# A change to a kernel

A Trainium2 kernel in Tile for eight cores. Each change is traced through the code before it is run; then its result is given, and at the end why.

## The inputs

From the reference program:

~~~python
kernel_name = 'mk_adj_resnorm_d2_adj_512_022de6'
def setup_float32(seed: int = 0):
    np.random.seed(seed)
    _w = jnp.asarray
    def _rec_inputs():
        import jax
        import jax.numpy as jnp
        _gk = jax.random.key(0)
        x = -0.0002928 + 1 * jax.random.normal(jax.random.fold_in(_gk, 1), (32, 512, 512), jnp.float32)
        _w = (1.0 + jnp.arange(512, dtype=jnp.float32)) ** -0.5
        _w = _w / _w.mean()
        _pij = jnp.clip(0.03125 * _w[:, None] * _w[None, :], 0.0, 1.0)
        _a = jax.random.uniform(jax.random.fold_in(_gk, 2), (512, 512)) < _pij
        _a = jnp.logical_or(_a, jnp.eye(512, dtype=bool))
        _af = _a.astype(jnp.float32)
        adj = _af
        return x, adj
    x, adj = _rec_inputs()
    def _L0_gnn_setup():
        import jax, jax.numpy as jnp
        import numpy as np
        B, N, D = (4, 2048, 512)
        H, HD = (8, 64)
        key = jax.random.key(0)
        ks = jax.random.split(key, 6)
        x = jax.random.normal(ks[0], (B, N, D), dtype=jnp.float32)
        adj = (jax.random.uniform(ks[1], (N, N)) < 0.1).astype(jnp.float32)
        adj = jnp.maximum(adj, jnp.eye(N, dtype=jnp.float32))
        s = 0.02
        Wq = jax.random.normal(ks[2], (D, H * HD), dtype=jnp.float32) * s
        Wk = jax.random.normal(ks[3], (D, H * HD), dtype=jnp.float32) * s
        Wv = jax.random.normal(ks[4], (D, H * HD), dtype=jnp.float32) * s
        bq = jnp.zeros((H * HD,), dtype=jnp.float32)
        bk = jnp.zeros((H * HD,), dtype=jnp.float32)
        bv = jnp.zeros((H * HD,), dtype=jnp.float32)
        return {'x': x, 'adj': adj, 'Wq': Wq, 'bq': bq, 'Wk': Wk, 'bk': bk, 'Wv': Wv, 'bv': bv}
    _L0_gnn_all = _L0_gnn_setup()
    _L0_gnn_in = {k: v for k, v in _L0_gnn_all.items() if k in ('Wq', 'bq', 'Wk', 'bk', 'Wv', 'bv', )}
    del _L0_gnn_all
    def _L1_gnn_setup():
        import jax, jax.numpy as jnp
        import numpy as np
        B, N, F_IN, F_OUT = (16, 2048, 512, 512)
        key = jax.random.key(0)
        k1, k2, k3 = jax.random.split(key, 3)
        x = jax.random.normal(k1, (B, N, F_IN), dtype=jnp.float32)
        adj = jax.random.uniform(k2, (N, N), dtype=jnp.float32)
        bound = np.sqrt(6.0 / F_OUT)
        weight = jax.random.uniform(k3, (F_IN, F_OUT), dtype=jnp.float32, minval=-bound, maxval=bound)
        bias = jnp.zeros((F_OUT,), dtype=jnp.float32)
        return {'x': x, 'adj': adj, 'weight': weight, 'bias': bias}
    _L1_gnn_all = _L1_gnn_setup()
    _L1_gnn_in = {k: v for k, v in _L1_gnn_all.items() if k in ('weight', 'bias', )}
    del _L1_gnn_all
    return {
        "x": x,
        "adj": adj,
        "L0_gnn_Wq": _L0_gnn_in["Wq"],
        "L0_gnn_bq": _L0_gnn_in["bq"],
        "L0_gnn_Wk": _L0_gnn_in["Wk"],
        "L0_gnn_bk": _L0_gnn_in["bk"],
        "L0_gnn_Wv": _L0_gnn_in["Wv"],
        "L0_gnn_bv": _L0_gnn_in["bv"],
        "L1_gnn_weight": _L1_gnn_in["weight"],
        "L1_gnn_bias": _L1_gnn_in["bias"],
    }
def setup_inputs():
    return {k: jnp.asarray(v).astype(jnp.bfloat16) for k, v in setup_float32(0).items()}
~~~

## The kernel

This version passes the check below.

~~~python
import concourse.bass as bass
import concourse.tile as tile
from concourse import mybir
from concourse.libnrt import get_dma_mask_from_physical, logical_to_physical_core_id, PhysicalAddress
from concourse.kernels.custom_comms.mesh import tile_mesh_allgather_device
from concourse.masks import make_identity
BF = mybir.dt.bfloat16
F32 = mybir.dt.float32
ALU = mybir.AluOpType
ACTF = mybir.ActivationFunctionType
ET = mybir.EngineType
NB = 4
NT = 4
NC = 4
H = 8
HD = 64
POOL_MASKS = (0, 2, 4, 10, 13)
POOL_MASKS_LAST = (0, 2, 4, 9, 11)
RZ_LO, RZ_HI = 1e-15, 1e12
def input_shard_spec():
    return {"x": (("core_a", "core_b", "hbm"), None, None)}
def rank0_route(arm):
    lead = arm.logical - arm.logical % 8
    phys = logical_to_physical_core_id(lead, arm.node_id_4)
    pa = PhysicalAddress.from_phys(phys, node_id=arm.node_id_4)
    return phys, pa
def kernel(tc, ins, outs):
    nc = tc.nc
    out = outs[0]
    x, adj = ins["x"], ins["adj"]
    groups = [list(range(8))]
    from contextlib import ExitStack
    with ExitStack() as st:
        const = st.enter_context(tc.sbuf_pool(name="const", bufs=1))
        io = st.enter_context(tc.sbuf_pool(name="io", bufs=2))
        work = st.enter_context(tc.sbuf_pool(name="work", bufs=2))
        pp = st.enter_context(tc.sbuf_pool(name="pp", bufs=6))
        fbp = st.enter_context(tc.sbuf_pool(name="fbp", bufs=2))
        small = st.enter_context(tc.sbuf_pool(name="small", bufs=8))
        ps_s = st.enter_context(tc.psum_pool(name="ps_s", bufs=2))
        ps_o = st.enter_context(tc.psum_pool(name="ps_o", bufs=2))
        ps_p = st.enter_context(tc.psum_pool(name="ps_p", bufs=2))
        dram = st.enter_context(tc.tile_pool(name="dram", bufs=1, space=bass.MemoryType.DRAM))
        xs = [const.tile([128, NT, 512], BF, name=f"x{b}") for b in range(NB)]
        def xr(b):
            return x[b].rearrange("(t p) c -> p t c", t=NT)
        wt = {n: const.tile([128, NC, 512], BF, name=n) for n in
              ("L0_gnn_Wq", "L0_gnn_Wk", "L0_gnn_Wv", "L1_gnn_weight")}
        def load_w(name, eng):
            eng.dma_start(out=wt[name][:], in_=ins[name].rearrange("(k p) o -> p k o", p=128))
        adj_sb = const.tile([128, NT, 512], BF, name="adj_sb")
        bqk = const.tile([128, 2, NC], BF, name="bqk")
        bqk_f = const.tile([128, 2, NC], F32, name="bqk_f")
        bv_b = const.tile([128, 512], BF, name="bv_b")
        bg_b = const.tile([128, 512], BF, name="bg_b")
        ident = const.tile([128, 128], BF, name="ident")
        warm = const.tile([128, 512], BF, name="warm")
        mhalf = const.tile([128, NT], F32, name="mhalf")
        maskT = const.tile([128, NT, 512], BF, name="maskT")
        anT = const.tile([128, NT, 512], BF, name="anT")
        negm = const.tile([128, NT, 512], BF, name="negm")
        deg = const.tile([128, NT], F32, name="deg")
        dinv = const.tile([128, NT], F32, name="dinv")
        dpos = const.tile([128, NT], F32, name="dpos")
        diag = const.tile([128, NT, 128], BF, name="diag")
        rz_all = const.tile([128, NB, 4, 2, 4], F32, name="rz_all")
        actw = const.tile([128, 1], F32, name="actw")
        eps = const.tile([128, 1], F32, name="eps")
        vs = []
        for i in range(2):
            v = const.tile([128, NT, H, HD + 1], BF, name=f"v{i}")
            vs.append(v)
        okc = const.tile([128, 128], F32, name="okc")
        flag = const.tile([128, 2], F32, name="flag")
        flag_all = const.tile([128, 8, 2], F32, name="flag_all")
        cnt = const.tile([128, 1], F32, name="cnt")
        flag_sum = const.tile([128, 1], F32, name="flag_sum")
        ones = const.tile([128, 1], F32, name="ones")
        ones_sq = const.tile([128, 128], BF, name="ones_sq")
        dinv_row = const.tile([128, 512], BF, name="dinv_row")
        bad_i = const.tile([1, 1], mybir.dt.int32, name="bad_i")
        recv = [dram.tile([8, 128, NT * 512], BF, name=f"recv{b}") for b in range(2)]
        chunks = [(2, 0, 2), (2, 2, 4)] + [(3, t, t + 1) for t in range(NT)]
        recv_l = [const.tile([128, 7, (hi - lo) * 512], BF, name=f"recv_l{b}_{lo}") for b, lo, hi in chunks]
        fb_in = dram.tile([128, NB * NT * 512], BF, name="fb_in")
        fb_out = dram.tile([8, 128, NB * NT * 512], BF, name="fb_out")
        man = tc.manual_schedule(engines={ET.PE, ET.Activation, ET.DVE, ET.Pool, ET.SP})
        man.__enter__()
        nc.vector.memset(warm[:], 0.0)
        nc.vector.memset(mhalf[:], -0.5)
        nc.vector.memset(actw[:], 1.0)
        nc.vector.memset(eps[:], 1e-5)
        nc.vector.memset(ones[:], 1.0)
        nc.gpsimd.memset(ones_sq[:], 1.0)
        xT0 = work.tile([128, NC, 512], BF, name="xT")
        nc.sync.dma_start_transpose(out=xT0[:], in_=x[0])
        def load_w_cols(name, eng, lo, hi):
            eng.dma_start(out=wt[name][:, :, lo:hi], in_=ins[name].rearrange("(k p) o -> p k o", p=128)[:, :, lo:hi])
        load_w_cols("L0_gnn_Wq", nc.sync, 0, 256)
        load_w_cols("L0_gnn_Wk", nc.scalar, 0, 256)
        nc.sync.dma_start(out=bqk[:, 0, :], in_=ins["L0_gnn_bq"].rearrange("(k p) -> p k", p=128))
        nc.scalar.dma_start(out=bqk[:, 1, :], in_=ins["L0_gnn_bk"].rearrange("(k p) -> p k", p=128))
        make_identity(nc, ident[:])
        nc.scalar.preload_act_table_set("natural_log_exp_and_others")
        adj_r = adj.rearrange("(t p) m -> p t m", t=NT)
        load_w("L0_gnn_Wv", nc.sync)
        nc.sync.dma_start(out=bv_b[:], in_=ins["L0_gnn_bv"][:].partition_broadcast(128))
        nc.sync.dma_start_transpose(out=anT[:], in_=adj[:, :])
        load_w_cols("L0_gnn_Wq", nc.sync, 256, 512)
        load_w_cols("L0_gnn_Wk", nc.sync, 256, 512)
        nc.sync.dma_start(out=adj_sb[:], in_=adj_r)
        nc.sync.dma_start(out=xs[0][:], in_=xr(0))
        for i in range(2):
            nc.gpsimd.memset(vs[i][:, :, :, HD:HD + 1], 1.0)
        nc.sync.dma_start(out=xs[1][:], in_=xr(1))
        nc.sync.dma_start(out=bg_b[:], in_=ins["L1_gnn_bias"][:].partition_broadcast(128))
        load_w("L1_gnn_weight", nc.sync)
        nc.sync.dma_start(out=xs[2][:], in_=xr(2))
        nc.sync.dma_start(out=xs[3][:], in_=xr(3))
        pw = ps_p.tile([128, 512], F32, name="pw", tag="p")
        for i in range(11):
            nc.tensor.matmul(pw[:], warm[:, 0:128], warm[:], start=True, stop=True)
        S = [dict() for _ in range(NB)]
        def adj_deg(t):
            nc.vector.tensor_reduce(out=deg[:, t:t + 1], in_=adj_sb[:, t, :], axis=mybir.AxisListType.X, op=ALU.add)
        def adj_stats():
            nc.vector.tensor_scalar(out=dpos[:], in0=deg[:], scalar1=0.0, scalar2=None, op0=ALU.is_gt)
            nc.vector.tensor_scalar(out=dinv[:], in0=deg[:], scalar1=1e-30, scalar2=None, op0=ALU.max)
            nc.gpsimd.tensor_tensor(out=dinv[:], in0=dinv[:], in1=mhalf[:], op=ALU.pow)
            nc.vector.tensor_tensor(out=dinv[:], in0=dinv[:], in1=dpos[:], op=ALU.mult)
            for t in range(NT):
                nc.gpsimd.tensor_scalar(out=diag[:, t, :], in0=ident[:], scalar1=dinv[:, t:t + 1], scalar2=None, op0=ALU.mult)
        def adj_src(t, m):
            return adj_sb[:, t, m * 128:(m + 1) * 128]
        def mask_unit(m):
            nc.vector.tensor_scalar(out=maskT[:, m, :], in0=anT[:, m, :], scalar1=0.0, scalar2=None, op0=ALU.not_equal)
        def dinv_row_unit():
            pt = ps_p.tile([128, 512], F32, name="ptA", tag="p")
            nc.tensor.matmul(pt[:], ones_sq[:], diag[:].rearrange("p t q -> p (t q)"), start=True, stop=True)
            nc.scalar.copy(dinv_row[:], pt[:])
        def an_scale(m):
            nc.vector.scalar_tensor_tensor(out=anT[:, m, :], in0=anT[:, m, :], scalar=dinv[:, m:m + 1], in1=dinv_row[:],
                                           op0=ALU.mult, op1=ALU.mult)
        def xT_unit(b, c2):
            d = S[b]
            if c2 == 0:
                d["xT"] = work.tile([128, NC, 512], BF, name="xT")
            pt = ps_p.tile([128, 2, 512], BF, name="ptx", tag="p")
            for t in range(NT):
                for c in range(2):
                    nc.tensor.transpose(pt[:, c, t * 128:(t + 1) * 128], xs[b][:, t, (2 * c2 + c) * 128:(2 * c2 + c + 1) * 128], ident[:])
            if b == 0 and c2 == 0:
                nc.scalar.copy(d["xT"][:, 0:2, :], pt[:])
            else:
                nc.vector.tensor_copy(d["xT"][:, 2 * c2:2 * c2 + 2, :], pt[:])
        def xT_dma(b):
            xT = S[b]["xT"] = work.tile([128, NC, 512], BF, name="xT")
            nc.sync.dma_start_transpose(out=xT[:], in_=x[b])
        def qk_unit(b, which, m):
            d = S[b]
            w = wt["L0_gnn_Wq" if which == 0 else "L0_gnn_Wk"]
            if "qT" not in d:
                d["qT"] = work.tile([128, NC, 512], BF, name="qT")
                d["kT"] = work.tile([128, NC, 512], BF, name="kT")
            dst = d["qT" if which == 0 else "kT"]
            pt = ps_p.tile([128, 512], F32, name="ptq", tag="p")
            for c in range(NC):
                nc.tensor.matmul(pt[:], w[:, c, m * 128:(m + 1) * 128], d["xT"][:, c, :], start=(c == 0), stop=(c == NC - 1))
            nc.scalar.activation(dst[:, m, :], pt[:], ACTF.Identity, bias=bqk_f[:, which, m:m + 1])
        def v_unit(b, t):
            d = S[b]
            d["v"] = vs[b % 2]
            pt = ps_p.tile([128, 512], F32, name="ptv", tag="p")
            for c in range(NC):
                nc.tensor.matmul(pt[:], d["xT"][:, c, t * 128:(t + 1) * 128], wt["L0_gnn_Wv"][:, c, :], start=(c == 0), stop=(c == NC - 1))
            nc.vector.tensor_tensor(out=d["v"][:, t, :, 0:HD], in0=pt[:].rearrange("p (h e) -> p h e", h=H),
                                    in1=bv_b[:].rearrange("p (h e) -> p h e", h=H), op=ALU.add)
        def row_stats(mv, src):
            stats = small.tile([128, 6], F32, name="stats")
            nc.vector.bn_stats(out=stats[:], in_=src)
            nc.vector.bn_aggr(out=mv, in_=stats[:])
        def rstd(mv, lo, hi):
            n = hi - lo
            lv = small.tile([128, NT], F32, name="lv")
            rs = small.tile([128, NT], F32, name="rs")
            nc.scalar.activation(lv[:, 0:n], mv[:, lo:hi, 1], ACTF.Ln, bias=eps[:])
            nc.scalar.activation(rs[:, 0:n], lv[:, 0:n], ACTF.Exp, scale=-0.5)
            return rs
        def masked_in_psum(k):
            return k >= 16 * NB - 4
        def negm_unit(m):
            nc.vector.tensor_scalar(out=negm[:, m, :], in0=maskT[:, m, :], scalar1=1.0, scalar2=1e30, op0=ALU.subtract, op1=ALU.mult)
        def emit_s(k):
            b, r = divmod(k, 16)
            pair, j = divmod(r, NT)
            d = S[b]
            s = d[("s", r)] = ps_s.tile([128, 2, 512], F32, name="s")
            if masked_in_psum(k):
                for hh in range(2):
                    nc.tensor.matmul(s[:, hh, :], ident[:], negm[:, j, :], start=True, stop=False)
            for hh in range(2):
                lo = hh * 64
                nc.tensor.matmul(s[:, hh, :], d["kT"][lo:lo + 64, pair, j * 128:(j + 1) * 128],
                                 d["qT"][lo:lo + 64, pair, :], start=not masked_in_psum(k), stop=True)
        def emit_exp(k):
            b, r = divmod(k, 16)
            p = S[b][("p", r)] = pp.tile([128, 2, 512], BF, name="p")
            nc.scalar.activation(p[:], S[b].pop(("s", r))[:], ACTF.Exp, scale=0.125)
        def emit_mask(k):
            if masked_in_psum(k):
                return
            b, r = divmod(k, 16)
            j = r % NT
            p = S[b][("p", r)]
            eng = nc.gpsimd if r in (POOL_MASKS if b + 1 < NB else POOL_MASKS_LAST) else nc.vector
            eng.tensor_tensor(out=p[:], in0=p[:], in1=maskT[:, j:j + 1, :].to_broadcast([128, 2, 512]), op=ALU.mult)
        def emit_av(k):
            b, r = divmod(k, 16)
            pair, j = divmod(r, NT)
            d = S[b]
            p = d.pop(("p", r))
            if j == 0:
                d["o"] = [ps_o.tile([128, 2, 2, HD + 1], F32, name="o") for _ in range(2)]
            for half in range(2):
                for ib in range(2):
                    i = half * 2 + ib
                    for hh in range(2):
                        nc.tensor.matmul(d["o"][half][:, ib, hh, :], p[:, hh, i * 128:(i + 1) * 128],
                                         d["v"][:, j, 2 * pair + hh, :],
                                         start=(j == 0 and ib == 0 and hh == 0), stop=(j == NT - 1 and ib == 1 and hh == 1))
        def norm(b, pair, half):
            d = S[b]
            if pair == 0 and half == 0:
                d["r"] = work.tile([128, NT, 512], BF, name="r")
                d["st1"] = small.tile([128, NT, 4, 6], F32, name="st1", bufs=2)
            o = d["o"][half]
            rz = rz_all[:, b, pair, half, :].rearrange("p (i h o) -> p i h o", i=2, h=2)
            nc.vector.reciprocal(rz, o[:, :, :, HD:HD + 1])
            dst = d["r"][:, 2 * half:2 * half + 2, pair * 128:(pair + 1) * 128].rearrange("p i (h e) -> p i h e", h=2)
            nc.vector.tensor_tensor(out=dst, in0=o[:, :, :, 0:HD], in1=rz.to_broadcast([128, 2, 2, HD]), op=ALU.mult)
        def ln1_add(b, pair, eng, lo=0, hi=NT):
            r = S[b]["r"][:, lo:hi, pair * 128:(pair + 1) * 128]
            eng.tensor_tensor(out=r, in0=r, in1=xs[b][:, lo:hi, pair * 128:(pair + 1) * 128], op=ALU.add)
        def ln1_stats(b, pair, lo=0, hi=NT):
            d = S[b]
            for t in range(lo, hi):
                nc.vector.bn_stats(out=d["st1"][:, t, pair, :], in_=d["r"][:, t, pair * 128:(pair + 1) * 128])
        def ln1_aggr(b, lo, hi):
            d = S[b]
            if lo == 0:
                d["x1"] = work.tile([128, NT, 512], BF, name="x1", bufs=1)
                d["x1b"] = work.tile([128, NT, 512], BF, name="x1b")
                d["mv1"] = small.tile([128, NT, 2], F32, name="mv1")
            for t in range(lo, hi):
                nc.vector.bn_aggr(out=d["mv1"][:, t, :], in_=d["st1"][:, t, :, :])
            d[("rs1", lo)] = rstd(d["mv1"], lo, hi)
        def ln1_norm(b, lo, hi):
            d = S[b]
            off = lo if ("rs1", lo) in d else 0
            rs = d[("rs1", off)]
            for t in range(lo, hi):
                nc.vector.tensor_scalar(out=d["x1"][:, t, :], in0=d["r"][:, t, :], scalar1=d["mv1"][:, t, 0:1],
                                        scalar2=rs[:, t - off:t - off + 1], op0=ALU.subtract, op1=ALU.mult)
                nc.gpsimd.tensor_tensor(out=d["x1b"][:, t, :], in0=d["x1"][:, t, :], in1=bg_b[:], op=ALU.add)
        def g1(b, k):
            d = S[b]
            if k == 0:
                d["uT"] = work.tile([128, NC, 512], BF, name="uT", bufs=1)
            pt = ps_p.tile([128, 512], F32, name="ptu", tag="p")
            for m in range(NT):
                nc.tensor.matmul(pt[:], d["x1"][:, m, k * 128:(k + 1) * 128], anT[:, m, :], start=(m == 0), stop=(m == NT - 1))
            nc.scalar.copy(d["uT"][:, k, :], pt[:])
        def g2_mm(b, t):
            d = S[b]
            if t == 0:
                d["y"] = io.tile([128, NT, 512], BF, name="yout")
                d["yt"] = work.tile([128, NT, 512], BF, name="yt", bufs=1)
                d["mv2"] = small.tile([128, NT, 2], F32, name="mv2")
            pt = d[("g2", t)] = ps_p.tile([128, 512], F32, name="pty", tag="p")
            for k in range(NC):
                nc.tensor.matmul(pt[:], d["uT"][:, k, t * 128:(t + 1) * 128], wt["L1_gnn_weight"][:, k, :], start=(k == 0), stop=(k == NC - 1))
        def g2_evac(b, t):
            d = S[b]
            y = d["yt"][:, t, :]
            nc.vector.tensor_tensor(out=y, in0=d.pop(("g2", t))[:], in1=d["x1b"][:, t, :], op=ALU.add)
            row_stats(d["mv2"][:, t, :], y)
        def g2_res(b, t):
            d = S[b]
            pt = d[("g2", t)] = ps_p.tile([128, 512], F32, name="pty", tag="p")
            nc.tensor.matmul(pt[:], ident[:], d["x1b"][:, t, :], start=True, stop=False)
            for k in range(NC):
                nc.tensor.matmul(pt[:], d["uT"][:, k, t * 128:(t + 1) * 128], wt["L1_gnn_weight"][:, k, :], start=False, stop=(k == NC - 1))
        def g2_res_stats(b, t):
            d = S[b]
            row_stats(d["mv2"][:, t, :], d[("g2", t)][:])
        def g2_res_prep(b, lo, hi):
            d = S[b]
            mv = d["mv2"]
            rs = rstd(mv, lo, hi)
            n = hi - lo
            nm = small.tile([128, 2, 2], F32, name="nm2")
            nc.scalar.activation(nm[:, 0, 0:n], mv[:, lo:hi, 0], ACTF.Identity, scale=-1.0)
            for t in range(lo, hi):
                nc.scalar.activation(nm[:, 1, t - lo:t - lo + 1], nm[:, 0, t - lo:t - lo + 1], ACTF.Identity, scale=rs[:, t - lo:t - lo + 1])
                d[("sb2", t)] = rs[:, t - lo:t - lo + 1], nm[:, 1, t - lo:t - lo + 1]
        def g2_res_norm(b, t):
            d = S[b]
            scale, bias = d.pop(("sb2", t))
            nc.scalar.activation(d["y"][:, t, :], d.pop(("g2", t))[:], ACTF.Identity, scale=scale, bias=bias)
        def g2(b, t):
            g2_mm(b, t)
            g2_evac(b, t)
        def ln2_rstd(b, lo, hi):
            d = S[b]
            rs = rstd(d["mv2"], lo, hi)
            nm = small.tile([128, NT], F32, name="nm")
            nc.vector.scalar_tensor_tensor(out=nm[:, 0:hi - lo], in0=d["mv2"][:, lo:hi, 0], scalar=-1.0, in1=rs[:, 0:hi - lo],
                                           op0=ALU.mult, op1=ALU.mult)
            d[("rs2", lo)] = (rs, nm)
        def ln2_norm(b, lo, hi, eng=None):
            d = S[b]
            rs, nm = d.pop(("rs2", lo))
            for t in range(lo, hi):
                if eng is None:
                    nc.scalar.activation(d["y"][:, t, :], d["yt"][:, t, :], ACTF.Identity, scale=rs[:, t - lo:t - lo + 1],
                                         bias=nm[:, t - lo:t - lo + 1])
                else:
                    eng.tensor_scalar(out=d["y"][:, t, :], in0=d["yt"][:, t, :], scalar1=d["mv2"][:, t, 0:1],
                                      scalar2=rs[:, t - lo:t - lo + 1], op0=ALU.subtract, op1=ALU.mult)
        def all_inc(arm, phys0):
            return sum(get_dma_mask_from_physical(logical_to_physical_core_id(arm.logical + r, arm.node_id_4), phys0).bit_count()
                       for r in range(1, 8))
        def send(b):
            yf = S[b]["y"][:].rearrange("p t c -> p (t c)")
            for arm in tc.SwitchCoreId([ET.Pool], n=256):
                rank = arm.logical % 8
                phys0, pa0 = rank0_route(arm)
                if rank == 0:
                    if b == 0:
                        cc.wait_entry_barrier(synchronizes=[])
                    cc.wait_inc(cc.sems[b], all_inc(arm, phys0), acquire=[recv[b][:]])
                else:
                    cc.remote_dma(recv[b][rank], yf, remote_sem=cc.sems[b], pid=pa0.pnc, routing_id=pa0.rid,
                                  dma_engine_mask=get_dma_mask_from_physical(int(arm) % 128, phys0))
            for arm in tc.SwitchCoreId([ET.SP], n=256):
                if arm.logical % 8 == 0:
                    nc.sync.dma_start(out=out[b].rearrange("(t p) c -> p t c", t=NT), in_=S[b]["y"][:])
                    for r in range(1, 8):
                        nc.sync.dma_start(out=out[r * NB + b].rearrange("(t p) c -> p t c", t=NT),
                                          in_=recv[b][r].rearrange("p (t c) -> p t c", t=NT))
        def send_chunk(b, lo, hi):
            c = chunks.index((b, lo, hi))
            sem = cc.sems[2 + c]
            y = S[b]["y"][:, lo:hi, :].rearrange("p t c -> p (t c)")
            for arm in tc.SwitchCoreId([ET.Pool], n=256):
                rank = arm.logical % 8
                phys0, pa0 = rank0_route(arm)
                if rank == 0:
                    if (b, lo) == (3, 0):
                        cc.wait_inc(sem, all_inc(arm, phys0) + 16, acquire=[recv_l[c][:], flag_all[:]])
                    else:
                        cc.wait_inc(sem, all_inc(arm, phys0), acquire=[recv_l[c][:]])
                else:
                    cc.remote_dma(recv_l[c][:, rank - 1, :], y, remote_sem=sem, pid=pa0.pnc, routing_id=pa0.rid,
                                  dma_engine_mask=get_dma_mask_from_physical(int(arm) % 128, phys0))
            dst = out.rearrange("(r b) (t p) c -> p r b t c", b=NB, t=NT)[:, :, b, lo:hi, :]
            for arm in tc.SwitchCoreId([ET.SP], n=256):
                if arm.logical % 8 == 0:
                    nc.sync.dma_start(out=dst[:, 0], in_=S[b]["y"][:, lo:hi, :])
                    rv = recv_l[c][:].rearrange("p r (t c) -> p r t c", c=512)
                    for t in range(lo, hi):
                        nc.sync.dma_start(out=dst[:, 1:8, t - lo], in_=rv[:, :, t - lo])
        def flag_send():
            rz = rz_all[:].rearrange("p b q h x -> p (b q h x)")
            nc.vector.tensor_scalar(out=okc[:], in0=rz, scalar1=RZ_LO, scalar2=RZ_HI, op0=ALU.max, op1=ALU.min)
            nc.vector.tensor_tensor(out=okc[:], in0=okc[:], in1=rz, op=ALU.is_equal)
            nc.vector.tensor_reduce(out=cnt[:], in_=okc[:], axis=mybir.AxisListType.X, op=ALU.add)
            nc.vector.tensor_scalar(out=flag[:], in0=cnt[:].to_broadcast([128, 2]), scalar1=127.5, scalar2=None, op0=ALU.is_lt)
            cc.remote_dma_broadcast_einops(flag_all[:], flag[:], remote_sem=cc.sems[4], repeat="R p f -> S p R f")
        def flag_recv():
            for arm in tc.SwitchCoreId([ET.Pool], n=256):
                if arm.logical % 8 != 0:
                    cc.wait_inc(cc.sems[4], 16, acquire=[flag_all[:]])
            nc.vector.tensor_reduce(out=flag_sum[:], in_=flag_all[:, :, 0], axis=mybir.AxisListType.X, op=ALU.add)
            pt = ps_p.tile([128, 512], F32, name="ptf", tag="p")
            nc.tensor.matmul(pt[0:1, 0:1], flag_sum[:], ones[:], start=True, stop=True)
            nc.vector.tensor_copy(bad_i[:], pt[0:1, 0:1])
        def fallback():
            addm = const.tile([128, NT, 512], BF, name="addm")
            for t in range(NT):
                for m in range(NT):
                    nc.vector.tensor_scalar(out=addm[:, t, m * 128:(m + 1) * 128], in0=adj_src(t, m), scalar1=0.0, scalar2=-1e9,
                                            op0=ALU.is_equal, op1=ALU.mult)
            for b in range(NB):
                d = S[b]
                d.clear()
                for c2 in range(2):
                    xT_unit(b, c2)
                for m in range(NC):
                    qk_unit(b, 0, m)
                    qk_unit(b, 1, m)
                for t in range(NT):
                    v_unit(b, t)
                d["r"] = work.tile([128, NT, 512], BF, name="r")
                d["st1"] = small.tile([128, NT, 4, 6], F32, name="st1", bufs=2)
                for pair in range(4):
                    for t in range(NT):
                        s = ps_s.tile([128, 2, 512], F32, name="s")
                        sm = fbp.tile([128, 2, 512], F32, name="sm")
                        p = pp.tile([128, 2, 512], BF, name="p")
                        mx = small.tile([128, 2], F32, name="mx")
                        for hh in range(2):
                            lo = hh * 64
                            nc.tensor.matmul(s[:, hh, :], d["qT"][lo:lo + 64, pair, t * 128:(t + 1) * 128],
                                             d["kT"][lo:lo + 64, pair, :], start=True, stop=True)
                            nc.vector.scalar_tensor_tensor(out=sm[:, hh, :], in0=s[:, hh, :], scalar=0.125, in1=addm[:, t, :],
                                                           op0=ALU.mult, op1=ALU.add)
                        nc.vector.tensor_reduce(out=mx[:], in_=sm[:], axis=mybir.AxisListType.X, op=ALU.max)
                        nc.vector.tensor_tensor(out=sm[:], in0=sm[:], in1=mx[:].rearrange("p (h o) -> p h o", o=1).to_broadcast([128, 2, 512]),
                                                op=ALU.subtract)
                        nc.scalar.activation(p[:], sm[:], ACTF.Exp)
                        pT = pp.tile([128, 2, 512], BF, name="p")
                        pt = ps_p.tile([128, 2, 512], BF, name="ptx", tag="p")
                        for hh in range(2):
                            for j in range(NT):
                                nc.tensor.transpose(pt[:, hh, j * 128:(j + 1) * 128], p[:, hh, j * 128:(j + 1) * 128], ident[:])
                        nc.vector.tensor_copy(pT[:], pt[:])
                        o = ps_o.tile([128, 2, HD + 1], F32, name="of", tag="o")
                        for hh in range(2):
                            for j in range(NT):
                                nc.tensor.matmul(o[:, hh, :], pT[:, hh, j * 128:(j + 1) * 128], d["v"][:, j, 2 * pair + hh, :],
                                                 start=(j == 0 and hh == 0), stop=(j == NT - 1 and hh == 1))
                        rz = small.tile([128, 2, 1], F32, name="rz")
                        nc.vector.reciprocal(rz[:], o[:, :, HD:HD + 1])
                        nc.vector.tensor_tensor(out=d["r"][:, t, pair * 128:(pair + 1) * 128].rearrange("p (h e) -> p h e", h=2),
                                                in0=o[:, :, 0:HD], in1=rz[:].to_broadcast([128, 2, HD]), op=ALU.mult)
                for pair in range(4):
                    ln1_add(b, pair, nc.vector)
                    ln1_stats(b, pair)
                ln1_aggr(b, 0, NT)
                ln1_norm(b, 0, NT)
                for k in range(NC):
                    g1(b, k)
                for t in range(NT):
                    g2(b, t)
                ln2_rstd(b, 0, NT)
                ln2_norm(b, 0, NT)
                nc.sync.dma_start(out=fb_in[:, b * NT * 512:(b + 1) * NT * 512], in_=d["y"][:].rearrange("p t c -> p (t c)"))
            tile_mesh_allgather_device(tc, fb_out[:], fb_in[:], replica_groups=groups)
            for r in range(8):
                for b in range(NB):
                    nc.sync.dma_start(out=out[r * NB + b].rearrange("(t p) c -> p t c", t=NT),
                                      in_=fb_out[r][:, b * NT * 512:(b + 1) * NT * 512].rearrange("p (t c) -> p t c", t=NT))
        LAG = 3
        NS = 16 * NB
        from functools import partial as P
        ext = {}
        def at(slot, f):
            ext.setdefault(slot, []).append(f)
        units = {k: [] for k in range(NS + LAG)}
        def put(b, r, *us):
            units[16 * b + r].extend(us)
        d = S[0]
        d["xT"] = xT0
        for w in (1, 0):
            nc.vector.tensor_copy(bqk_f[:, w, :], bqk[:, w, :])
        for w in (1, 0):
            qk_unit(0, w, 0)
        def Q(b, m):
            return P(qk_unit, b, 0, m)
        def K(b, m):
            return P(qk_unit, b, 1, m)
        def V(b, t):
            return P(v_unit, b, t)
        put(0, 0, V(0, 0))
        for m in range(4):
            at(0, P(mask_unit, m))
        put(0, 1, V(0, 1), Q(0, 1))
        put(0, 2, V(0, 2), K(0, 1))
        put(0, 3, V(0, 3))
        put(0, 4, Q(0, 2))
        put(0, 5, K(0, 2))
        put(0, 6, Q(0, 3))
        put(0, 8, K(0, 3))
        at(0, P(xT_dma, 1))
        at(9, P(xT_dma, 2))
        at(24, P(xT_dma, 3))
        put(0, 10, Q(1, 0))
        put(0, 11, K(1, 0))
        put(0, 12, V(1, 0))
        put(0, 13, V(1, 1))
        put(0, 14, Q(1, 1))
        put(0, 15, K(1, 1))
        for t in range(NT):
            at(5 + 2 * t, P(adj_deg, t))
        at(12, adj_stats)
        G1 = [[P(g1, b, k) for k in range(NC)] for b in range(NB)]
        G2 = [[P(g2, b, t) for t in range(NT)] for b in range(NB)]
        put(1, 0, Q(2, 0))
        put(1, 1, V(1, 2), K(2, 0))
        put(1, 2, V(1, 3))
        put(1, 1, P(dinv_row_unit))
        for t in range(NT):
            at(18 + t, P(an_scale, t))
            at(25 + t, P(negm_unit, t))
        put(2, 0, Q(3, 0))
        put(2, 1, V(2, 2))
        put(2, 2, V(2, 3))
        put(2, 3, K(3, 0))
        for b in (1, 2):
            put(b, 4, Q(b, 2))
            put(b, 5, K(b, 2))
            put(b, 6, Q(b, 3))
            put(b, 7, K(b, 3), G1[b - 1][0])
            put(b, 8, G1[b - 1][1])
            put(b, 9, G1[b - 1][2], V(b + 1, 0))
            put(b, 10, G1[b - 1][3])
            put(b, 11, V(b + 1, 1), G2[b - 1][0])
            put(b, 12, G2[b - 1][1])
            put(b, 13, Q(b + 1, 1))
            put(b, 14, K(b + 1, 1), G2[b - 1][2])
            put(b, 15, G2[b - 1][3])
        put(3, 0, Q(3, 2))
        put(3, 1, V(3, 2))
        put(3, 2, V(3, 3))
        put(3, 3, K(3, 2))
        put(3, 4, Q(3, 3))
        put(3, 5, K(3, 3))
        put(3, 6, G1[2][0])
        put(3, 7, G1[2][1], G1[2][2])
        put(3, 8, G1[2][3])
        put(3, 9, G2[2][0])
        put(3, 10, P(g2_res, 2, 1))
        put(3, 11, P(g2_res, 2, 2))
        put(3, 13, P(g2_res, 2, 3))
        at(58, P(ln1_add, 3, 1, nc.gpsimd))
        at(58, P(g2_res_stats, 2, 1))
        at(58, P(ln2_rstd, 2, 0, 1))
        at(58, P(g2_res_prep, 2, 1, 2))
        at(58, P(g2_res_norm, 2, 1))
        at(59, P(ln1_stats, 3, 1))
        at(59, P(ln2_norm, 2, 0, 1, nc.vector))
        at(60, P(send_chunk, 2, 0, 2))
        at(60, P(g2_res_stats, 2, 2))
        at(62, P(g2_res_stats, 2, 3))
        at(63, P(g2_res_prep, 2, 2, 4))
        at(63, P(g2_res_norm, 2, 2))
        at(63, P(g2_res_norm, 2, 3))
        at(64, P(send_chunk, 2, 2, 4))
        for b in range(NB):
            e = 16 * b + LAG
            for pair in range(3):
                if b + 1 == NB and pair == 2:
                    at(62, P(ln1_add, b, pair, nc.vector))
                    at(63, P(ln1_stats, b, pair))
                else:
                    if (b, pair) != (NB - 1, 1):
                        at(e + 4 * pair + 4, P(ln1_add, b, pair, nc.gpsimd))
                    if (b, pair) != (NB - 1, 1):
                        at(e + 4 * pair + (6 if b + 1 < NB else 5), P(ln1_stats, b, pair))
            if b + 1 < NB:
                e += 16
                at(e, P(ln1_add, b, 3, nc.vector))
                at(e + 1, P(ln1_stats, b, 3))
                at(e + 1, P(ln1_aggr, b, 0, NT))
                at(e + 2, P(ln1_norm, b, 0, 2))
                at(e + (2 if b + 2 == NB else 3), P(ln1_norm, b, 2, 4))
        def run_unit(u, k):
            u()
            if u.func is g2:
                b, t = u.args
                if b < 2 and t % 2:
                    at(k + 1, P(ln2_rstd, b, t - 1, t + 1))
                    at(k + 2, P(ln2_norm, b, t - 1, t + 1))
                if t == NT - 1:
                    at(k + 5, P(send, b))
        for k in range(NS + LAG):
            if k == 30:
                coll = tc.collective(replica_groups=groups, shared_outs=[flag_all[:]] + [r[:] for r in recv + recv_l], sems=2 + len(chunks))
                cc = coll.__enter__()
            turn = k % 4 == (LAG + 3) % 4
            def av(k):
                if k >= LAG:
                    emit_av(k - LAG)
                    if turn and k < NS + LAG - 1:
                        for half in range(2):
                            norm((k - LAG) // 16, (k - LAG) % 16 // 4, half)
            if turn:
                av(k)
            us = list(units.get(k, []))
            between = k > 16 and k % 16 > 0 and bool(us) and us[0].func in (qk_unit, g1)
            if k < NS and k % 2 == 0:
                emit_s(k)
                emit_s(k + 1)
                emit_exp(k)
                if not between:
                    emit_exp(k + 1)
            if 1 <= k < NS:
                emit_mask(k - 1)
            h = 0 if turn else (len(us) + 1) // 2
            if k < NS and k % 2 == 0 and between:
                run_unit(us.pop(0), k)
                emit_exp(k + 1)
                h = max(h - 1, 0)
            for u in us[:h]:
                run_unit(u, k)
            if not turn:
                av(k)
            if k == NS - 1:
                emit_mask(k)
            for u in us[h:]:
                run_unit(u, k)
            for f in ext.get(k, []):
                f()
        b = NB - 1
        d = S[b]
        rzs = [rz_all[:, b, 3, half, :].rearrange("p (i h o) -> p i h o", i=2, h=2) for half in range(2)]
        dst = [d["r"][:, 2 * half:2 * half + 2, 384:512].rearrange("p i (h e) -> p i h e", h=2) for half in range(2)]
        for half in range(2):
            nc.vector.reciprocal(rzs[half], d["o"][half][:, :, :, HD:HD + 1])
        nc.vector.tensor_tensor(out=dst[0], in0=d["o"][0][:, :, :, 0:HD], in1=rzs[0].to_broadcast([128, 2, 2, HD]), op=ALU.mult)
        for i in range(2):
            for hh in range(2):
                nc.scalar.activation(dst[1][:, i, hh, :], d["o"][1][:, i, hh, 0:HD], ACTF.Identity, scale=rzs[1][:, i, hh, :])
        for half in range(2):
            ln1_add(b, 3, nc.vector, 2 * half, 2 * half + 2)
            ln1_stats(b, 3, 2 * half, 2 * half + 2)
            ln1_aggr(b, 2 * half, 2 * half + 2)
        for half in range(2):
            ln1_norm(b, 2 * half, 2 * half + 2)
        flag_send()
        pw = ps_p.tile([128, 512], F32, name="pw", tag="p")
        for i in range(10):
            nc.tensor.matmul(pw[:], warm[:, 0:128], warm[:], start=True, stop=True)
        d["uT"] = work.tile([128, NC, 512], BF, name="uT", bufs=1)
        accs = {}
        def g1_rows(n, part):
            if part == 0:
                accs[n] = ps_s.tile([128, 2, 512], F32, name="s")[:, 0, :].rearrange("p (k n) -> p k n", k=NC)
            acc = accs[n]
            for m in (2 * part, 2 * part + 1):
                for k in range(NC):
                    nc.tensor.matmul(acc[:, k, :], d["x1"][:, m, k * 128:(k + 1) * 128], anT[:, m, n * 128:(n + 1) * 128],
                                     start=(k == 0 and m == 0), stop=(k == NC - 1 and m == NT - 1))
            if part == 1:
                nc.scalar.copy(d["uT"][:, :, n * 128:(n + 1) * 128], acc)
        d["y"] = io.tile([128, NT, 512], BF, name="yout")
        d["mv2"] = small.tile([128, NT, 2], F32, name="mv2")
        for part in range(2):
            g1_rows(0, part)
        for t in range(NT):
            pt = ps_p.tile([128, 512], F32, name="pty", tag="p")
            nc.tensor.matmul(pt[:], ident[:], d["x1b"][:, t, :], start=True, stop=False)
            if t + 1 < NT:
                g1_rows(t + 1, 0)
            for k in range(NC):
                nc.tensor.matmul(pt[:], d["uT"][:, k, t * 128:(t + 1) * 128], wt["L1_gnn_weight"][:, k, :], start=False, stop=(k == NC - 1))
            if t + 1 < NT:
                g1_rows(t + 1, 1)
            row_stats(d["mv2"][:, t, :], pt[:])
            rs = rstd(d["mv2"], t, t + 1)
            nc.vector.tensor_scalar(out=d["y"][:, t, :], in0=pt[:], scalar1=d["mv2"][:, t, 0:1], scalar2=rs[:, 0:1],
                                    op0=ALU.subtract, op1=ALU.mult)
            send_chunk(b, t, t + 1)
        flag_recv()
        coll.__exit__(None, None, None)
        man.__exit__(None, None, None)
        bad = nc.values_load(bad_i[0:1, 0:1])
        with tc.If(bad > 0):
            fallback()
~~~

## The check

Each version is built for the chip and then run in the instruction-level simulator with its race detector on. The run must end, and the outputs must be finite and agree with the reference within bounds. A version can fail by a data race, a semaphore race, a deadlock, NaN or inf, wrong values, a read of memory that it has not written, or a refusal by the build. The simulator fills memory that was never written with NaN and refuses most reads of bytes that still belong to an earlier tile. Tile gives a tile its slot at its first write; tiles of one tag take their slots in the order in which the code first writes them, while other ready work may be reordered; a deadlock over slots is found when the kernel is built.

## Change 1, to the kernel above

~~~diff
--- before.py
+++ after.py
@@ -74,13 +74,15 @@
         flag = const.tile([128, 2], F32, name="flag")
         flag_all = const.tile([128, 8, 2], F32, name="flag_all")
         cnt = const.tile([128, 1], F32, name="cnt")
+        sync_all = const.tile([128, 8, 2], F32, name="sync_all")
+        sync_got = const.tile([128, 8], F32, name="sync_got")
         flag_sum = const.tile([128, 1], F32, name="flag_sum")
         ones = const.tile([128, 1], F32, name="ones")
         ones_sq = const.tile([128, 128], BF, name="ones_sq")
         dinv_row = const.tile([128, 512], BF, name="dinv_row")
         bad_i = const.tile([1, 1], mybir.dt.int32, name="bad_i")
         recv = [dram.tile([8, 128, NT * 512], BF, name=f"recv{b}") for b in range(2)]
-        chunks = [(2, 0, 2), (2, 2, 4)] + [(3, t, t + 1) for t in range(NT)]
+        chunks = [(2, 0, 2), (2, 2, 3), (2, 3, 4)] + [(3, t, t + 1) for t in range(NT)]
         recv_l = [const.tile([128, 7, (hi - lo) * 512], BF, name=f"recv_l{b}_{lo}") for b, lo, hi in chunks]
         fb_in = dram.tile([128, NB * NT * 512], BF, name="fb_in")
         fb_out = dram.tile([8, 128, NB * NT * 512], BF, name="fb_out")
@@ -350,12 +352,14 @@
                                           in_=recv[b][r].rearrange("p (t c) -> p t c", t=NT))
         def send_chunk(b, lo, hi):
             c = chunks.index((b, lo, hi))
-            sem = cc.sems[2 + c]
+            sem = cc.sems[c]
             y = S[b]["y"][:, lo:hi, :].rearrange("p t c -> p (t c)")
             for arm in tc.SwitchCoreId([ET.Pool], n=256):
                 rank = arm.logical % 8
                 phys0, pa0 = rank0_route(arm)
                 if rank == 0:
+                    if c == 0:
+                        cc.wait_entry_barrier(synchronizes=[])
                     if (b, lo) == (3, 0):
                         cc.wait_inc(sem, all_inc(arm, phys0) + 16, acquire=[recv_l[c][:], flag_all[:]])
                     else:
@@ -376,11 +380,11 @@
             nc.vector.tensor_tensor(out=okc[:], in0=okc[:], in1=rz, op=ALU.is_equal)
             nc.vector.tensor_reduce(out=cnt[:], in_=okc[:], axis=mybir.AxisListType.X, op=ALU.add)
             nc.vector.tensor_scalar(out=flag[:], in0=cnt[:].to_broadcast([128, 2]), scalar1=127.5, scalar2=None, op0=ALU.is_lt)
-            cc.remote_dma_broadcast_einops(flag_all[:], flag[:], remote_sem=cc.sems[4], repeat="R p f -> S p R f")
+            cc.remote_dma_broadcast_einops(flag_all[:], flag[:], remote_sem=cc.sems[3], repeat="R p f -> S p R f")
         def flag_recv():
             for arm in tc.SwitchCoreId([ET.Pool], n=256):
                 if arm.logical % 8 != 0:
-                    cc.wait_inc(cc.sems[4], 16, acquire=[flag_all[:]])
+                    cc.wait_inc(cc.sems[3], 16, acquire=[flag_all[:]])
             nc.vector.tensor_reduce(out=flag_sum[:], in_=flag_all[:, :, 0], axis=mybir.AxisListType.X, op=ALU.add)
             pt = ps_p.tile([128, 512], F32, name="ptf", tag="p")
             nc.tensor.matmul(pt[0:1, 0:1], flag_sum[:], ones[:], start=True, stop=True)
@@ -546,7 +550,8 @@
         at(63, P(g2_res_prep, 2, 2, 4))
         at(63, P(g2_res_norm, 2, 2))
         at(63, P(g2_res_norm, 2, 3))
-        at(64, P(send_chunk, 2, 2, 4))
+        at(64, P(send_chunk, 2, 2, 3))
+        at(64, P(send_chunk, 2, 3, 4))
         for b in range(NB):
             e = 16 * b + LAG
             for pair in range(3):
@@ -576,7 +581,15 @@
                     at(k + 5, P(send, b))
         for k in range(NS + LAG):
             if k == 30:
-                coll = tc.collective(replica_groups=groups, shared_outs=[flag_all[:]] + [r[:] for r in recv + recv_l], sems=2 + len(chunks))
+                coll = tc.collective(replica_groups=groups, shared_outs=[sync_all[:]] + [r[:] for r in recv], sems=3)
+                cc = coll.__enter__()
+            if k == 53:
+                cc.remote_dma_broadcast_einops(sync_all[:], mhalf[:, 0:2], remote_sem=cc.sems[2], repeat="R p f -> S p R f")
+            if k == 57:
+                cc.wait_inc(cc.sems[2], 16, acquire=[sync_all[:]])
+                nc.gpsimd.tensor_copy(sync_got[:], sync_all[:, :, 0])
+                coll.__exit__(None, None, None)
+                coll = tc.collective(replica_groups=groups, shared_outs=[flag_all[:]] + [r[:] for r in recv_l], sems=len(chunks))
                 cc = coll.__enter__()
             turn = k % 4 == (LAG + 3) % 4
             def av(k):
~~~

### Trace

1. The hunks in order.
 - Two new `const` tiles: `sync_all` [128,8,2] F32 (64 B a partition) and `sync_got` [128,8] F32 (32 B).
 - `chunks` goes from 6 to 7 entries: (2,2,4) becomes (2,2,3) and (2,3,4). `recv_l` follows it.
 - `send_chunk` uses `cc.sems[c]` instead of `cc.sems[2 + c]`; rank 0 calls `wait_entry_barrier` at c == 0.
 - The flag semaphore goes from `sems[4]` to `sems[3]`, in the broadcast and in the wait.
 - Slot 64 sends two chunks instead of one.
 - The collective opened at k == 30 has 3 semaphores and shares `sync_all` and `recv`. A broadcast is issued at k == 53. At k == 57 come a wait, a Pool copy, an exit and a second collective with 7 semaphores sharing `flag_all` and `recv_l`.

2. Space, in bytes a partition.
 - Large const tiles: xs 16384, weights 16384, adj_sb 4096, bv_b, bg_b and warm 3072, ident 256, maskT, anT and negm 12288, diag 1024, rz_all 512, vs 8320, okc 512, ones_sq 256, dinv_row 1024, addm 4096. `recv_l` was 7·(2+2+4·1)·1024 = 57344 and is now 7·(2+1+1+4)·1024 = 57344. Sum 125568.
 - Small const tiles padded to 32 B: about 480.
 - work: xT, qT, kT, r and x1b doubled, 40960; x1, uT and yt single, 12288. io 8192, pp 12288, fbp 8192. Sum 81920.
 - small: nine tags of 8·32 = 256 plus st1 2·384 = 768, sum 3072.
 - Total 211040 before, 211136 after, against about 208 KiB = 212992 (the Trainium skill's SBUF page gives that usable size). It fits by about 1,700 B, and the change adds only 96. What `tile_mesh_allgather_device` takes is not printed, and the change does not touch it.

3. Chunk indices. The list is 0:(2,0,2), 1:(2,2,3), 2:(2,3,4), 3:(3,0,1), 4:(3,1,2), 5:(3,2,3), 6:(3,3,4). Names `recv_l2_0`, `recv_l2_2`, `recv_l2_3`, `recv_l3_0`… are distinct. Every call (slot 60, twice at 64, four in the tail) is in the list. The largest index, `cc.sems[6]`, lies inside `sems=len(chunks)` = 7. For (2,3,4), `dst` has one t; the loop runs t = 3, with `dst[:, 1:8, 0]` and `rv[:, :, 0]`, both [128,7,512]. The `y` slice is [128,512], matching `recv_l[2][:, rank-1, :]`. Closed.

4. Flag semaphore. (3,0) now has c = 3, and rank 0 waits `all_inc(arm, phys0) + 16` on `sems[3]`. The broadcast adds its 16 to `sems[3]`, and other ranks wait 16 on `sems[3]`. Before, (3,0) had c = 2 and 2 + c = 4, so the pairing is preserved. On rank 0 a partial mixture of the two sources cannot satisfy the full sum.

5. Do both `send(b)` calls land in the first collective? `run_unit` registers `send` when `u.func is g2` and t == 3. G2[0][3] is at 16+15 = 31, so `send(0)` is at 36. G2[1][3] is at 47, so `send(1)` is at 52. For b = 2 only t = 0 goes through `g2`; the others are `g2_res`, so no `send(2)` exists. Both calls fall in 30..57 and use `sems[0]` and `sems[1]` of 3. The nested functions read `cc` at call time, so slot 60 and later see the second object. Closed.

6. The sync broadcast. Its source is `mhalf[:, 0:2]`, set by `nc.vector.memset(mhalf[:], -0.5)` and not rewritten afterwards. Its shape [128,2] and target [128,8,2] match those of `flag` and `flag_all` with the same pattern. Each core sends once at 53 and each waits 16 at 57, the number that `flag_recv` uses for one such broadcast. The copy reads `sync_all[:, :, 0]` after `acquire=[sync_all[:]]`; input and output are SBUF tiles on Pool, [128,8] both, so no PSUM operand occurs. `sync_got` has no reader, which is harmless.

7. Can the cores hang at 57? Rank 0's Pool issues, in order: entry wait and `sems[0]` wait at 36, `sems[1]` wait at 52, broadcast at 53, wait at 57. Ranks 1–7 issue remote DMAs at 36 and 52, the broadcast, then the wait. Rank 0's waits need only those sends, which do not need anything that rank 0 does after entering. All eight broadcasts can therefore be issued before any core must pass 57. The Pool stall delays later masks and `ln1_add`, but no peer needs those before 57. No cycle.

8. Could a second-collective increment reach a semaphore still in use by the first, if the seven overlap the three physically? Suppose rank 3 passes 57 early.
 - Its 16 includes rank 0's broadcast, which rank 0's Pool issues after its waits on `sems[0]` and `sems[1]`. Those two are consumed.
 - `sems[2]` of rank 0 may still be pending when rank 3 enters. Rank 3's chunk goes out only behind the new entry barrier, and rank 0 enters after its own `cc.wait_inc(cc.sems[2], 16, ...)`. This leans on `remote_dma` itself honouring entry: the printed senders never call `wait_entry_barrier`, and its body is not printed.
 - Entry signals: rank 3's second signal could reach a core still waiting on the first entry only if that core had not yet sent its sync broadcast, which follows its first entry. Rank 3 waited for that broadcast. Closed by the wait at 57.

9. Is the second entry barrier consumed on every core? Rank 0 calls it at c == 0, at slot 60, the collective's first use; ranks 1–7 make their first `remote_dma` there. This mirrors `if b == 0` in `send`. Later, `flag_send` broadcasts from all ranks, after slot 60 on each. No use precedes 60.

10. Data in the shared buffers. `recv_l` and `flag_all` have no writer before 57, and `const` has one buffer per tile, so a late entry leaves no earlier access to collide with. Reads of `recv[0]` and `recv[1]` by SP come from DRAM tiles that the second collective does not share. The Trainium skill says that a DMA's data has landed only at the full increment; each read of `recv_l[c]` follows the acquiring wait for the full `all_inc`. The two sends at 64 read `y` of b = 2, t = 2 and t = 3, written by `g2_res_norm` at 63. Closed.

11. Weighing. Counts, indices, shapes and space hold. The riskiest new access is the reuse of semaphores across the two collectives. The line that closes it is `cc.wait_inc(cc.sems[2], 16, acquire=[sync_all[:]])`, placed after rank 0's waits and ahead of the exit, together with the entry barrier at c == 0. The residual doubt is how exit and entry treat semaphores, which is not printed. The forecast is a pass.

Verdict before the run: it passes the check (chance of passing: 77 in 100).

### Result

The version passed the check.

## Why change 1 passed

A near version failed with a semaphore race:

~~~text
concourse.bass_interp.WorkerRaceCondition: Worker process crashed during simulation: 1 (exit code 1), 2 (exit code 1), 3 (exit code 1), 4 (exit code 1), 5 (exit code 1), 6 (exit code 1), 7 (exit code 1), 8 (exit code 1)
[cut]
~~~

From that version to this one:

~~~diff
--- before.py
+++ after.py
@@ -75,4 +75,6 @@
         flag_all = const.tile([128, 8, 2], F32, name="flag_all")
         cnt = const.tile([128, 1], F32, name="cnt")
+        sync_all = const.tile([128, 8, 2], F32, name="sync_all")
+        sync_got = const.tile([128, 8], F32, name="sync_got")
         flag_sum = const.tile([128, 1], F32, name="flag_sum")
         ones = const.tile([128, 1], F32, name="ones")
@@ -580,7 +582,11 @@
         for k in range(NS + LAG):
             if k == 30:
-                coll = tc.collective(replica_groups=groups, shared_outs=[r[:] for r in recv], sems=2)
+                coll = tc.collective(replica_groups=groups, shared_outs=[sync_all[:]] + [r[:] for r in recv], sems=3)
                 cc = coll.__enter__()
+            if k == 53:
+                cc.remote_dma_broadcast_einops(sync_all[:], mhalf[:, 0:2], remote_sem=cc.sems[2], repeat="R p f -> S p R f")
             if k == 57:
+                cc.wait_inc(cc.sems[2], 16, acquire=[sync_all[:]])
+                nc.gpsimd.tensor_copy(sync_got[:], sync_all[:, :, 0])
                 coll.__exit__(None, None, None)
                 coll = tc.collective(replica_groups=groups, shared_outs=[flag_all[:]] + [r[:] for r in recv_l], sems=len(chunks))
~~~

The version most easily breaks where the first collective is left and the second is opened. The lines that keep it right are the broadcast at `if k == 53:` and the `cc.wait_inc(cc.sems[2], 16, acquire=[sync_all[:]])` at 57 that announces its 16.

By the settled rule for eight cores, `cc.wait_inc(cc.sems[2], 16, acquire=[sync_all[:]])` only announces the count and holds no engine. A later access to `sync_all` waits. The copy is such an access and runs on Pool. It needs 2 from each of 8 senders, 16 in all, so it ends only after every core's broadcast at `if k == 53:`, which the code writes after `send(1)` at slot 52. The second collective's Pool work then stands behind it.

The near version has no `sync_all`, broadcast, wait or copy; it closes one collective at 57 and opens the next. A fast core could then signal for the second collective while a peer was still in the first. Nothing orders such an increment after the peer's wait or after the increments that this wait counted, which the detector reports. Its message shows workers 1 to 8 crashed but names no semaphore or pair, so the exact pair is not known.

On a chip. No chip run of this version is shown, and a pass in the simulator leaves that open.

The trace in hindsight. The forecast was right; step 8 decided it, on partly wrong grounds.
- Step 7, "rank 0's Pool issues, in order: entry wait and `sems[0]` wait": `wait_inc` executes nothing, so 36 and 52 put no wait for `sems[0]` or `sems[1]` on Pool. At 57 the copy waits.
- Step 8, "Those two are consumed": on rank 0 accesses to `recv[0]` and `recv[1]`, the printed ones being on SP, wait for those counts, and the broadcast at 53 accesses neither, so it does not show it.
- Steps 8 and 11 credit the wait at 57, which itself only announces the count.

The space sum recounts to 211136, with about 1,700 left. Step 8's doubt about `remote_dma` honouring entry rests on unprinted code. The pass settles the outcome in the simulator, not that mechanism.

To carry over. When a kernel closes one collective and opens another that signals on the same semaphore, check that each core's signal for the second is ordered after every peer's wait in the first or after the increments that this wait counted, as here by the broadcast at 53, whose 16 the `wait_inc` at 57 announces.
